# A change to a kernel

A Trainium2 kernel in raw Bass. Each change is traced through the code before it is run; then its result is given, and at the end why.

## The inputs

From the reference program:

~~~python
kernel_name = 'mk_conv_preact_d2_conv_nchw512_361ed1'
~~~

The reference program's inputs, by name, type and shape:

~~~text
x: float32 [8, 512, 32, 32]
L0_conv_Wqkv: float32 [512, 1536]
L0_conv_bqkv: float32 [1536]
L0_conv_Wout: float32 [512, 512]
L0_conv_bout: float32 [512]
L1_conv_ln_w: float32 [512]
L1_conv_ln_b: float32 [512]
L1_conv_wq: float32 [8, 64, 64]
L1_conv_wk: float32 [8, 64, 64]
L1_conv_wv: float32 [8, 64, 64]
L1_conv_w_out: float32 [512, 512]
L1_conv_b_out: float32 [512]
L1_conv_off_dw_w: float32 [64, 1, 6, 6]
L1_conv_off_dw_b: float32 [64]
L1_conv_off_pw_w: float32 [2, 64]
L1_conv_cpb_w1: float32 [128, 2]
L1_conv_cpb_b1: float32 [128]
L1_conv_cpb_w2: float32 [128, 128]
L1_conv_cpb_b2: float32 [128]
L1_conv_cpb_w3: float32 [1, 128]
L1_conv_cpb_b3: float32 [1]
~~~

## The kernel

This version passes the check below. Parts that the changes do not touch are left out, as marked.

~~~python
from contextlib import ExitStack
import concourse.bass as bass
from concourse import mybir
ALU = mybir.AluOpType
ACT = mybir.ActivationFunctionType
F32 = mybir.dt.float32
F32R = mybir.dt.float32r
BF16 = mybir.dt.bfloat16
AX = mybir.AxisListType
P = 128
B, C, HW = 8, 512, 1024
CT = C // P
HEADS, D = 8, 64
PAIRS = HEADS // 2
KT = HW // P
TILES = HEADS * KT
GROUP_TILES = 8
WIN = 16
PX = 64
PTS = 4
PXT = HW // P
GN_EPS, LN_EPS = 1e-5, 1e-6
UNITS = WIN * PTS // 2
ROWS = 7
SEG = WIN * PTS * C // 4
QSTEP, KSTEP = 4, 5
def ring_uses():
    names = [("v", n) for n in range(4)] + [("q", 0), ("k", 0), ("s", 0), ("s", 1)]
    for m in range(TILES):
        if m + 2 < TILES:
            names.append(("s", m + 2))
        if m // 16 + 1 < PAIRS and m % 16 == QSTEP:
            names.append(("q", m // 16 + 1))
        if m // 16 + 1 < PAIRS and m % 16 == KSTEP:
            names.append(("k", m // 16 + 1))
    names += [("o0", n) for n in range(CT)]
    names += [("tp", n) for n in range(4)] + [("tc", n) for n in range(CT)] + [("lq", n) for n in range(CT)]
    names += [("kv", 0), ("kvp", 0), ("sim", 0)]
    names += [("h2", n) for n in range(UNITS)] + [("bt", 0)]
    names += [("at", n) for n in range(CT)] + [("av", n) for n in range(CT)] + [("o1", n) for n in range(CT)]
    return {name: n for n, name in enumerate(names)}
USE = ring_uses()
assert len(USE) % 2 == 0
RING_PER = len(USE) // 2
DVE_STEPS = 39
def build(nc, x, wqkv, bqk, bv, wo0, bo0, lnw, lnb, wqT, wkT, wvT, woT, bo1, dww, dwb, pwT,
          w1T, b1, w2T, b2, w3c, b3, c_ident, c_gavg, c_gxy, c_grid, out):
    with ExitStack() as ctx:
        def sb(name, shape, dt=F32):
            return ctx.enter_context(nc.sbuf_tensor(name, shape, dt))
        def sem(name):
            return ctx.enter_context(nc.semaphore(name))
        W = sb("w_qkv", [P, CT, 3 * C])
        WO0 = sb("w_out0", [P, CT, C])
        WO1 = sb("w_out1", [P, CT, C])
        WQB = sb("wq_blocks", [P, CT, P])
        WKB = sb("wk_blocks", [P, CT, P])
        WVB = sb("wv_blocks", [P, CT, P])
        BQK = sb("b_qk", [P, 8])
        VB = sb("b_v", [P, C])
        BO0 = sb("b_out0", [P, CT])
        BO1 = sb("b_out1", [P, CT])
        LNW = sb("ln_w", [P, C])
        LNB = sb("ln_b", [P, C])
        CW = sb("conv_w", [P, 36])
        CB = sb("conv_b", [P, 1])
        PWZ = sb("off_pw", [P, 4])
# ... lines 68 to 77 left out
        IDENT = sb("ident", [P, P])
        GAVG = sb("group_average", [P, P])
        GXY = sb("point_grid", [64, 16])
        GRID = sb("pixel_grid", [64, 16])
        NEGHALF = sb("neg_half", [P, 8])
        ONES = sb("ones", [P, SEG * 4 // P], BF16)
        X = sb("x_image", [P, CT, HW])
        QK = sb("qk_stacks", [P, 2, 3, 2, HW], F32R)
        arena = sb("arena", [P, 19456])
        V = arena[:, 0:4096].rearrange("p (t c) -> p t c", c=C)
        PB = arena[:, 4096:7168].rearrange("p (n k) -> p n k", n=3)
        PT = arena[:, 7168:15360].rearrange("p (h t q) -> p h t q", h=2, t=KT)
        OT = arena[:, 15360:19456].rearrange("p (t q) -> p t q", t=CT)
        A = arena[:, 0:4096].rearrange("p (t q) -> p t q", t=CT)
        XP = arena[:, 4096:8192].rearrange("p (t c) -> p t c", t=PXT)
        OL = arena[:, 4096:8192].rearrange("p (t q) -> p t q", t=CT)
        Q1 = arena[:, 8192:12288].rearrange("p (t q) -> p t q", t=CT)
        AZ = arena[:, 8192:12288]
        RR = arena[:, 12288:16384].bitcast(BF16)
        PROD = arena[:, 12288:15488].rearrange("p (n e) -> p n e", n=2)
        YS = arena[:, 12288:14336].rearrange("p (n q) -> p n q", n=2)
        H2 = arena[:, 16384:19456].rearrange("p (n q) -> p n q", n=3)
        E = arena[0:64, 16384:17920].bitcast(BF16).rearrange("p (b c) -> p b c", b=6)
        LNI = arena[0:64, 18432:18688].rearrange("p (a b) -> p a b", a=2)
        LNO = arena[0:64, 18688:18944].rearrange("p (a b) -> p a b", a=2)
        HAT = arena[0:64, 18944:19072].rearrange("p (a b) -> p a b", b=8)
        BSR = arena[:, 16384:16896]
        BS = arena[:, 16896:17152].rearrange("p (b t e) -> p b t e", b=PXT, t=CT)
        XR = PB
        H1H = QK[:, 0, 0]
        H1L = QK[:, 0, 1]
        PAUSE = sb("pause_dve", [P, 1])
        POOL_PAUSE = sb("pause_pool", [P, 1])
        PW = sb("pixel_weights", [P, C])
        BNS = sb("bn_stats", [P, CT, 2, 6])
        GST = sb("channel_stats", [P, CT, 2])
        GSS = sb("group_stats", [P, CT, 2])
        SQ = sb("mean_squares", [P, CT])
        GVE = sb("group_var", [P, CT])
        GRS = sb("group_rstd", [P, CT])
        LVE = sb("ln_var", [P, PXT])
        LRS = sb("ln_rstd", [P, PXT])
        LNS = sb("ln_bn", [P, PXT, 6])
        LMV = sb("ln_mean_var", [P, PXT, 2])
        NM = sb("neg_max", [P, TILES])
        SS = sb("exp_sums", [P, TILES])
        RC = sb("recips", [P, GROUP_TILES])
        RT = sb("recips_T", [GROUP_TILES, P])
        RB = sb("recips_b", [P, 512])
        T4 = sb("conv_sums", [P, 256])
        TG = sb("conv_gelu", [P, CT, 64])
        OFF = sb("offsets", [64, 16])
        VXY = sb("vgrid", [64, 16])
        IXY = sb("sample_xy", [64, 16])
        WT = sb("pixel_weights_T", [P, PXT, CT, 16])
        KV = sb("sampled", [P, CT, 64])
        KZ = sb("k_blocks", [P, CT, WIN, 8])
        VZ = sb("v_blocks", [P, CT, P])
        FP = sb("log_parts", [64, 3, P], BF16)
        FR = sb("log_rest", [64, P])
        SM = sb("sim", [P, PXT * CT, 8])
        SMX = sb("sim_max", [P, 64])
        SMS = sb("sim_sum", [P, 64])
        BIG = ctx.enter_context(nc.psum_tensor("big", [P, 2, HW], F32))
        TB = ctx.enter_context(nc.psum_tensor("turned", [P, 2, 512], F32))
        OB = ctx.enter_context(nc.psum_tensor("out_acc", [P, 512], F32))
        MB = ctx.enter_context(nc.psum_tensor("misc", [P, 512], F32))
        rows_dram = nc.dram_tensor("mlp_rows", [ROWS, WIN * PTS * C], BF16).ap()
        w1_dram = nc.dram_tensor("mlp_w1_dram", [3, ROWS, P], BF16).ap()
        zeroed = sem("zeroed")
# ... lines 148 to 153 left out
        free = [sem("ring_free0"), sem("ring_free1")]
# ... lines 155 to 160 left out
        q_hi = sem("q_hi")
        k_hi = sem("k_hi")
        dup = sem("dup")
        mx = sem("mx")
        t_full = [sem("turned_full0"), sem("turned_full1")]
        t_free = [sem("turned_free0"), sem("turned_free1")]
        av_full = sem("av_full")
        ot_done = sem("ot_done")
        rc_done = sem("rc_done")
        rc_turned = sem("rc_turned")
        rt_done = sem("rt_done")
        rb_full = sem("rb_full")
        rb_done = sem("rb_done")
# ... lines 174 to 199 left out
        y_out = [sem("y_out0"), sem("y_out1")]
        dve_step = sem("dve_step")
        pool_step = sem("pool_step")
        def slot(name):
            return BIG[:, USE[name] % 2]
        def wait_full(eng, name, i):
            eng.wait_ge(full[USE[name] % 2], i * RING_PER + USE[name] // 2 + 1)
        def wait_free(eng, name, i):
            eng.wait_ge(free[USE[name] % 2], i * RING_PER + USE[name] // 2 + 1)
        def wait_emptied(eng, name, i):
            eng.wait_ge(free[USE[name] % 2], i * RING_PER + USE[name] // 2 + 2)
        def filled(ins, name):
            ins.then_inc(full[USE[name] % 2], 1)
        def freed(ins, name):
            ins.then_inc(free[USE[name] % 2], 1)
        def az_window(w):
            at = AZ[w * 64:(w + 1) * 64, w * 4:w * 4 + 1]
            return bass.AP(at.tensor, at.offset, [[at.ap[0][0], 64], [C + 8, PXT], [64, 8], [1, 4]])
        block = ctx.enter_context(nc.Block())
        @block.sync
        def _(sp):
# ... lines 221 to 231 left out
            for dst, src in loads:
                sp.dma_start(dst, src).then_inc(w_in, 16)
            sp.wait_ge(zeroed, 1)
            padded = [(W3Z[:, 31:32], w3c)]
            for h in range(2):
# ... lines 237 to 240 left out
            for dst, src in padded:
                sp.dma_start(dst, src).then_inc(w_in, 16)
            assert len(loads) + len(padded) == N_LOADS
            sp.wait_ge(w1_split, 1)
            for j in range(3):
                sp.dma_start(w1_dram[:, 2 * j:2 * j + 2].rearrange("i c m -> c i m"),
                             WB1P[0:2]).then_inc(w1_out, 16)
            sp.dma_start(w1_dram[:, 6:7].rearrange("i c m -> c i m"), WB1P[2:3]).then_inc(w1_out, 16)
            sp.dma_start(rows_dram[6].rearrange("(p n) -> p n", p=P), ONES[:]).then_inc(w1_out, 16)
            sp.wait_ge(w1_out, 16 * 5)
            for s in range(4):
                sp.dma_start(W1R[32 * s:32 * s + 3 * ROWS], w1_dram.rearrange("i b m -> (i b) m")).then_inc(w1_in, 16)
            with sp.Fori(0, B) as i:
                xi = x[i].rearrange("(t p) n -> p t n", p=P)
                yi = out[i].rearrange("(t p) n -> p t n", p=P)
                assert USE[("o1", CT - 1)] == len(USE) - 1
                sp.wait_ge(free[1], i * RING_PER + 1)
                sp.dma_start(X[:], xi).then_inc(x_in, 16)
                for p in range(PAIRS):
                    wait_emptied(sp, ("k", p), i)
                    for part in (1, 2):
                        for h in range(2):
                            own, other = slice(64 * h, 64 * h + 64), slice(64 - 64 * h, 128 - 64 * h)
                            sp.dma_start(QK[other, p % 2, part, h].bitcast(F32),
                                         QK[own, p % 2, part, h].bitcast(F32)).then_inc(dup, 16)
                sp.wait_ge(t_full[1], i * TILES + TILES + 3)
                for t in range(CT):
                    if t >= 2:
                        wait_emptied(sp, ("o0", t - 2), i)
                    sp.dma_start(XR[:, t % 2], xi[:, t]).then_inc(xr_in[t % 2], 16)
                sp.wait_ge(e_done, i + 1)
                sp.dma_start(rows_dram[0:6].rearrange("b (p n) -> p b n", p=64), E).then_inc(rows_out, 16)
                sp.wait_ge(rows_out, i * 16 + 16)
                for s in range(4):
                    for d in range(3):
                        sp.dma_start(RR[32 * s + ROWS * d:32 * s + ROWS * d + ROWS],
                                     rows_dram[:, SEG * s:SEG * (s + 1)]).then_inc(rows_in, 16)
                for t in range(CT):
                    wait_emptied(sp, ("o1", t), i)
                    sp.dma_start(yi[:, t], YS[:, t % 2]).then_inc(y_out[t % 2], 16)
            for s in range(2):
                sp.wait_ge(y_out[s], 16 * B * CT // 2 + 16)
        @block.gpsimd
        def _(pool):
            pool.memset(NEGHALF[:], -0.5).then_inc(pool_step, 1)
            pool.wait_ge(pool_step, 1)
            with pool.Fori(0, B) as i:
                def rstd(dst, src, n, ready, done, k):
                    pool.wait_ge(ready, k)
                    pool.tensor_tensor(dst, src, NEGHALF[:, 0:n], ALU.pow).then_inc(done, 1)
                rstd(GRS[:], GVE[:], CT, gn_var, gn_rstd, i * 2 + 1)
                rstd(GRS[:], GVE[:], CT, gn_var, gn_rstd, i * 2 + 2)
# ... lines 293 to 297 left out
        def _(pe):
            def project(name, i, weights, n0, moving):
                wait_free(pe, name, i)
                for n in range(2):
                    for k in range(CT):
                        mm = pe.matmul(slot(name)[:, 512 * n:512 * n + 512], weights[:, k, n0:n0 + P],
                                       moving[:, k, 512 * n:512 * n + 512], start=(k == 0), stop=(k == CT - 1))
                filled(mm, name)
            def scores(m, i):
                p, hf, h, j = m // 16, m // 8 % 2, m // 4 % 2, m % 4
                wait_free(pe, ("s", m), i)
                if m % 16 == 0:
                    pe.wait_ge(dup, (i * PAIRS + p + 1) * 64)
                q0 = 512 * hf + 128 * j
                for n in range(2):
                    for part in (1, 2):
                        mm = pe.matmul(slot(("s", m))[:, 512 * n:512 * n + 512], QK[:, p % 2, 0, h, q0:q0 + P],
                                       QK[:, p % 2, part, h, 512 * n:512 * n + 512],
                                       start=(part == 1), stop=(part == 2))
                filled(mm, ("s", m))
            def turn(m, i):
                wait_emptied(pe, ("s", m), i)
                for half in range(2):
                    pe.wait_ge(t_free[half], i * TILES + m + 1)
                    for k in range(4):
                        kt = 4 * half + k
                        mm = pe.transpose(TB[:, half, k * P:(k + 1) * P], PB[:, m % 3, kt * P:(kt + 1) * P], IDENT[:])
                    mm.then_inc(t_full[half], 1)
            def value_product(g, i):
                p = g // 2
                pe.wait_ge(t_free[0], i * TILES + 8 * g + 9)
                pe.wait_ge(t_free[1], i * TILES + 8 * g + 9)
                pe.wait_ge(ot_done, i * 8 + g + 1)
                for kt in range(KT):
                    for h in range(2):
                        hc = (2 * p + h) * D
                        mm = pe.matmul(OB[D * h:D * h + D, :], V[:, kt, hc:hc + D], PT[:, h, kt],
                                       start=(kt == 0), stop=(kt == KT - 1))
                mm.then_inc(av_full, 1)
                pe.wait_ge(rc_done, i * 8 + g + 1)
                pe.transpose(MB[0:8, 0:P], RC[:], IDENT[:]).then_inc(rc_turned, 1)
            def spread_recips(g, i):
                pe.wait_ge(rt_done, i * 8 + g + 1)
                for j in range(4):
                    for h in range(2):
                        row = 4 * h + j
                        mm = pe.matmul(MB[D * h:D * h + D, P * j:P * (j + 1)],
                                       IDENT[0:8, row:row + 1].broadcast_to([8, D]), RT[:],
                                       start=(j == 0), stop=True, skip_group_check=True)
                mm.then_inc(rb_full, 1)
# ... lines 348 to 350 left out
            with pe.Fori(0, B) as i:
# ... lines 352 to 365 left out
                scores(0, i)
                scores(1, i)
                for m in range(TILES):
                    turn(m, i)
                    if m + 2 < TILES:
                        scores(m + 2, i)
                    nxt = m // 16 + 1
                    if nxt < PAIRS and m % 16 == QSTEP:
                        project(("q", nxt), i, W, P * nxt, X)
                    if nxt < PAIRS and m % 16 == KSTEP:
                        project(("k", nxt), i, W, C + P * nxt, X)
                    if m % 8 == 0 and m:
                        value_product(m // 8 - 1, i)
                    if m % 8 == 1 and m > 1:
                        spread_recips(m // 8 - 1, i)
                value_product(7, i)
                spread_recips(7, i)
                pe.wait_ge(ot_done, i * 8 + 9)
# ... lines 384 to 443 left out
                def mlp1(u):
                    if u:
                        pe.wait_ge(h1_done, i * UNITS + u)
                    for w in range(2):
                        row = 2 * u + w
                        s, o = row // 16, row % 16 * 512
                        rows = slice(32 * s, 32 * s + 3 * ROWS)
                        mm = pe.matmul(TB[:, w], W1R[rows], RR[rows, o:o + 512], start=True, stop=True)
                    mm.then_inc(h1_full, 1)
                def mlp2(u):
                    wait_free(pe, ("h2", u), i)
                    pe.wait_ge(h1_done, i * UNITS + u + 1)
                    ops = ((W2H, H1H), (W2H, H1L), (W2L, H1H))
                    for n, (w, h) in enumerate(ops):
                        for c in range(2):
                            mm = pe.matmul(slot(("h2", u))[:, 512 * c:512 * c + 512], w[:],
                                           h[:, u % 2, 512 * c:512 * c + 512], start=(n == 0), stop=(n == 2))
                    filled(mm, ("h2", u))
                def mlp3(v):
                    wait_emptied(pe, ("h2", 2 * v), i)
                    wait_emptied(pe, ("h2", 2 * v + 1), i)
                    for j in range(4):
                        mm = pe.matmul(OB[32 * j:32 * j + 32, :], W3Z[:, 31 - v:63 - v],
                                       H2[:, (2 * v + j // 2) % 3, 512 * (j % 2):512 * (j % 2) + 512],
                                       start=(v == 0), stop=(v == WIN - 1), skip_group_check=True)
                    mm.then_inc(l3_done, 1)
# ... lines 470 to 502 left out
        def _(act):
            with act.Fori(0, B) as i:
                def high(name, part, first, p, done):
                    wait_full(act, (name, p), i)
                    for h in range(2):
                        rows = slice(64 * h, 64 * h + 64)
                        a = act.activation(QK[rows, p % 2, part, h], slot((name, p))[rows], ACT.Identity,
                                           bias=BQK[rows, first + p:first + p + 1])
                    a.then_inc(done, 1)
                def exp(m):
                    act.wait_ge(mx, i * TILES + m + 1)
                    act.wait_ge(t_full[1], i * TILES + m + 1)
                    freed(act.activation(PB[:, m % 3], slot(("s", m)), ACT.Exp, bias=NM[:, m:m + 1],
                                         accum_out=SS[:, m:m + 1]), ("s", m))
                def copy_turned(m):
                    act.wait_ge(t_full[0], i * TILES + m + 1)
                    if m % 8 == 0 and m:
                        act.wait_ge(av_full, i * 8 + m // 8)
                    h, j = m // 4 % 2, m % 4
                    act.activation(PT[:, h, 0:4, P * j:P * j + P], TB[:, 0].rearrange("p (k q) -> p k q", k=4),
                                   ACT.Copy).then_inc(t_free[0], 1)
                def copy_recips(g):
                    act.wait_ge(rc_turned, i * 8 + g + 1)
                    act.activation(RT[:], MB[0:8, 0:P], ACT.Copy).then_inc(rt_done, 1)
                def copy_spread(g):
                    act.wait_ge(rb_full, i * 8 + g + 1)
                    act.activation(RB[:], MB[:], ACT.Copy).then_inc(rb_done, 1)
                high("q", 0, 0, 0, q_hi)
                high("k", 1, 4, 0, k_hi)
                for m in range(-1, TILES):
                    if m + 1 < TILES:
                        exp(m + 1)
                    if m >= 0:
                        copy_turned(m)
                        nxt = m // 16 + 1
                        if nxt < PAIRS and m % 16 == QSTEP:
                            high("q", 0, 0, nxt, q_hi)
                        if nxt < PAIRS and m % 16 == KSTEP:
                            high("k", 1, 4, nxt, k_hi)
                        if m % 8 == 0 and m:
                            copy_recips(m // 8 - 1)
                        if m % 8 == 1 and m > 1:
                            copy_spread(m // 8 - 1)
                copy_recips(7)
                copy_spread(7)
# ... lines 548 to 560 left out
                act.wait_ge(off_full, i + 1)
                act.activation(OFF[:], MB[0:64, 0:16], ACT.Tanh).then_inc(off_done, 1)
                act.wait_ge(log_in, i + 1)
                act.activation(LNO.rearrange("p a b -> p (a b)"), LNI.rearrange("p a b -> p (a b)"),
                               ACT.Ln, bias=1.0).then_inc(log_out, 1)
                def relu1(u):
                    act.wait_ge(h1_full, i * UNITS + u + 1)
                    if u >= 2:
                        wait_full(act, ("h2", u - 2), i)
                    act.activation(H1H[:, u % 2], TB[:].rearrange("p s n -> p (s n)"), ACT.Relu).then_inc(h1_hi, 1)
                relu1(0)
                for u in range(UNITS):
# ... lines 573 to 579 left out
                act.wait_ge(l3_done, i * WIN + WIN)
                act.activation(BSR, OB[:], ACT.Identity, bias=B3[:, 0:1]).then_inc(bsr_done, 1)
                act.wait_ge(sm_in, i + 1)
                act.activation(SM[:].rearrange("p a b -> p (a b)"), SM[:].rearrange("p a b -> p (a b)"),
                               ACT.Exp).then_inc(sm_exp, 1)
                for t in (0, 2):
                    wait_full(act, ("at", t), i)
# ... lines 587 to 593 left out
        def _(dve):
# ... lines 595 to 597 left out
            for s in (free[0], free[1], t_free[0], t_free[1], ot_done):
                dve.sem_inc(s, 1)
            dve.sem_inc(t_full[1], 3)
# ... lines 601 to 604 left out
            def setup(ins):
                steps[0] += 1
                ins.then_inc(dve_step, 1)
                dve.wait_ge(dve_step, steps[0])
# ... lines 609 to 615 left out
            setup(dve.tensor_copy(W2H[:], W2[:]))
            dve.tensor_tensor(W2L[:], W2[:], W2H[:].bitcast(F32), ALU.subtract).then_inc(w_ready, 1)
            first = steps[0]
            with dve.Fori(0, B) as i:
                n_steps = [0]
                def link(ins):
                    n_steps[0] += 1
                    ins.then_inc(dve_step, 1)
                    dve.wait_ge(dve_step, i * DVE_STEPS + first + n_steps[0])
                def group_stats(k):
                    for t in range(CT):
                        for s in range(2):
                            ins = dve.bn_stats(BNS[:, t, s], X[:, t, 512 * s:512 * s + 512])
                    link(ins)
                    dve.memset(PAUSE[:], 0.0)
                    for t in range(CT):
                        ins = dve.bn_aggr(GST[:, t], BNS[:, t].rearrange("p s e -> p (s e)"))
                    link(ins)
                    link(dve.tensor_tensor(SQ[:], GST[:, :, 0], GST[:, :, 0], ALU.mult))
                    dve.tensor_tensor(GST[:, :, 1], GST[:, :, 1], SQ[:], ALU.add).then_inc(gn_in, 1)
                    dve.wait_ge(gn_sum, i * 2 + k + 1)
                    link(dve.tensor_copy(GSS[:].rearrange("p t s -> p (t s)"), MB[:, 0:8]))
                    link(dve.tensor_tensor(SQ[:], GSS[:, :, 0], GSS[:, :, 0], ALU.mult))
                    link(dve.tensor_tensor(GVE[:], GSS[:, :, 1], SQ[:], ALU.subtract))
                    dve.tensor_scalar(GVE[:], GVE[:], 0.0, GN_EPS, ALU.max, ALU.add).then_inc(gn_var, 1)
                    dve.wait_ge(gn_rstd, i * 2 + k + 1)
                def low(name, part, first_b, p, hi):
                    dve.wait_ge(hi, i * PAIRS + p + 1)
                    wait_full(dve, (name, p), i)
                    for h in range(2):
                        own, other = slice(64 * h, 64 * h + 64), slice(64 - 64 * h, 128 - 64 * h)
                        dst = QK[other, p % 2, 0, h] if name == "q" else QK[own, p % 2, 2, h]
                        ins = dve.scalar_tensor_tensor(out=dst, in0=slot((name, p))[own],
                                                       scalar=BQK[own, first_b + p:first_b + p + 1],
                                                       in1=QK[own, p % 2, part, h].bitcast(F32),
                                                       op0=ALU.add, op1=ALU.subtract)
                    freed(ins, (name, p))
                def row_max(m):
                    wait_full(dve, ("s", m), i)
                    dve.tensor_reduce(NM[:, m:m + 1], slot(("s", m)), AX.X, ALU.max, negate=True).then_inc(mx, 1)
                def copy_turned(m):
                    dve.wait_ge(t_full[1], i * TILES + m + 4)
                    if m % 8 == 0 and m:
                        dve.wait_ge(av_full, i * 8 + m // 8)
                    h, j = m // 4 % 2, m % 4
                    dve.tensor_copy(PT[:, h, 4:8, P * j:P * j + P], TB[:, 1].rearrange("p (k q) -> p k q", k=4))\
                        .then_inc(t_free[1], 1)
                def recips(g):
                    for m in (8 * g + 6, 8 * g + 7):
                        wait_emptied(dve, ("s", m), i)
                    dve.reciprocal(RC[:], SS[:, 8 * g:8 * g + 8]).then_inc(rc_done, 1)
                def outputs(g):
                    dve.wait_ge(rb_done, i * 8 + g + 1)
                    dve.wait_ge(av_full, i * 8 + g + 1)
                    dve.tensor_tensor(OT[:, g // 2, 512 * (g % 2):512 * (g % 2) + 512], OB[:], RB[:], ALU.mult)\
                        .then_inc(ot_done, 1)
# ... lines 672 to 681 left out
                low("k", 1, 4, 0, k_hi)
                for m in range(-1, TILES):
                    if m + 1 < TILES:
                        row_max(m + 1)
                    if m >= 0:
                        if m % 8 == 0 and m:
                            recips(m // 8 - 1)
                        copy_turned(m)
                        nxt = m // 16 + 1
                        if nxt < PAIRS and m % 16 == QSTEP + 1:
                            low("q", 0, 0, nxt, q_hi)
                        if nxt < PAIRS and m % 16 == KSTEP + 1:
                            low("k", 1, 4, nxt, k_hi)
                        if m % 8 == 2 and m > 2:
                            outputs(m // 8 - 1)
                recips(7)
                outputs(7)
# ... lines 699 to 719 left out
                link(ins)
                dve.tensor_scalar(LVE[:], LMV[:, :, 1], LN_EPS, None, ALU.add).then_inc(ln_var, 1)
                dve.wait_ge(ln_rstd, i + 1)
                for r in range(PXT):
# ... lines 724 to 732 left out
                for s in range(2):
                    dve.wait_ge(y_out[s], i * 32 + 16)
                for n in range(4):
                    oy, ox = n // 2, n % 2
# ... lines 737 to 806 left out
                def low1(u):
                    dve.wait_ge(h1_hi, i * UNITS + u + 1)
                    dve.scalar_tensor_tensor(out=H1L[:, u % 2], in0=TB[:].rearrange("p s n -> p (s n)"), scalar=0.0,
                                             in1=H1H[:, u % 2].bitcast(F32), op0=ALU.max, op1=ALU.subtract)\
                        .then_inc(h1_done, 1)
# ... lines 812 to 855 left out
N_LOADS = 22 + 9
def windowed(ap):
    return ap.rearrange("p (a b y x) -> p a y b x", a=4, b=4, y=8)
def raster(ap):
    return ap.rearrange("p (a y b x) -> p a y b x", a=4, y=8, b=4)
def kernel(**inputs):
# ... lines 862 to 865 left out
    def tiles(a):
        return np.ascontiguousarray(a.reshape(-1, P).T)
    part = np.arange(P)
    group = (part[:, None] // 16 == part[None, :] // 16).astype(np.float32) / 16
    pt = np.arange(64) % PTS
    gxy = np.tile(np.stack([pt % 2, pt // 2], 1), (1, 8)).astype(np.float32)
# ... lines 872 to 904 left out
    args = {n: nc.dram_tensor(f"in_{n}", a.shape, F32, kind="ExternalInput").ap() for n, a in arrays.items()}
    args["out"] = nc.dram_tensor("out", (B, C, HW), F32, kind="ExternalOutput").ap()
# ... lines 907 to 910 left out
~~~

## The check

Each version is built for the chip and then run in the instruction-level simulator with its race detector on. The run must end, and the outputs must be finite and agree with the reference within bounds. A version can fail by a data race, a semaphore race, a deadlock, NaN or inf, wrong values, a read of memory that it has not written, or a refusal by the build. The simulator fills memory that was never written with NaN and refuses most reads of bytes that still belong to an earlier tile. The race detector takes semaphore waits and drains, with what follows from them, as order. Queue order serves between TensorE's matmuls and transposes, except in the row-tile case below; on another engine it does not order a compute instruction's write after an earlier compute instruction's read, whatever the distance. It also counts as data races, when nothing orders them, two engines on one PSUM bank and 32-partition quadrant, reads included; two matmuls from different row tiles of one tiling mode into one bank and quadrant; and two Pool instructions in which different Q7 cores both read or both write the same 16 partitions, the cores being counted from each operand's start partition. A wait on an engine's compute instruction covers its earlier compute instructions. Most reads of SBUF or PSUM bytes last written under another tensor's name are refused, padding included.

## Change 1, to the kernel above

~~~diff
--- before.py
+++ after.py
@@ -14,7 +14,6 @@
 PAIRS = HEADS // 2
 KT = HW // P
 TILES = HEADS * KT
-GROUP_TILES = 8
 WIN = 16
 PX = 64
 PTS = 4
@@ -23,16 +22,13 @@
 UNITS = WIN * PTS // 2
 ROWS = 7
 SEG = WIN * PTS * C // 4
-QSTEP, KSTEP = 4, 5
+STEPS = PAIRS * KT
+PIECES = 4
+def piece_of(n):
+    p, j = n // KT + 1, n % KT
+    return (p, j // 2, j % 2) if p < PAIRS else None
 def ring_uses():
-    names = [("v", n) for n in range(4)] + [("q", 0), ("k", 0), ("s", 0), ("s", 1)]
-    for m in range(TILES):
-        if m + 2 < TILES:
-            names.append(("s", m + 2))
-        if m // 16 + 1 < PAIRS and m % 16 == QSTEP:
-            names.append(("q", m // 16 + 1))
-        if m // 16 + 1 < PAIRS and m % 16 == KSTEP:
-            names.append(("k", m // 16 + 1))
+    names = [("v", n) for n in range(4)] + [("q", 0), ("k", 0)] + [("s", m) for m in range(TILES)]
     names += [("o0", n) for n in range(CT)]
     names += [("tp", n) for n in range(4)] + [("tc", n) for n in range(CT)] + [("lq", n) for n in range(CT)]
     names += [("kv", 0), ("kvp", 0), ("sim", 0)]
@@ -82,12 +78,12 @@
         NEGHALF = sb("neg_half", [P, 8])
         ONES = sb("ones", [P, SEG * 4 // P], BF16)
         X = sb("x_image", [P, CT, HW])
-        QK = sb("qk_stacks", [P, 2, 3, 2, HW], F32R)
-        arena = sb("arena", [P, 19456])
+        QK = sb("qk_halves", [P, 2, 4, HW], F32R)
+        arena = sb("arena", [P, 20480])
         V = arena[:, 0:4096].rearrange("p (t c) -> p t c", c=C)
-        PB = arena[:, 4096:7168].rearrange("p (n k) -> p n k", n=3)
-        PT = arena[:, 7168:15360].rearrange("p (h t q) -> p h t q", h=2, t=KT)
-        OT = arena[:, 15360:19456].rearrange("p (t q) -> p t q", t=CT)
+        PB = arena[:, 4096:8192].rearrange("p (n k) -> p n k", n=4)
+        PT = arena[:, 8192:16384].rearrange("p (b h t q) -> p b h t q", b=2, h=2, t=KT)
+        OT = arena[:, 16384:20480].rearrange("p (t q) -> p t q", t=CT)
         A = arena[:, 0:4096].rearrange("p (t q) -> p t q", t=CT)
         XP = arena[:, 4096:8192].rearrange("p (t c) -> p t c", t=PXT)
         OL = arena[:, 4096:8192].rearrange("p (t q) -> p t q", t=CT)
@@ -104,8 +100,8 @@
         BSR = arena[:, 16384:16896]
         BS = arena[:, 16896:17152].rearrange("p (b t e) -> p b t e", b=PXT, t=CT)
         XR = PB
-        H1H = QK[:, 0, 0]
-        H1L = QK[:, 0, 1]
+        H1H = QK[:, 0, 0:2]
+        H1L = QK[:, 0, 2:4]
         PAUSE = sb("pause_dve", [P, 1])
         POOL_PAUSE = sb("pause_pool", [P, 1])
         PW = sb("pixel_weights", [P, C])
@@ -121,9 +117,8 @@
         LMV = sb("ln_mean_var", [P, PXT, 2])
         NM = sb("neg_max", [P, TILES])
         SS = sb("exp_sums", [P, TILES])
-        RC = sb("recips", [P, GROUP_TILES])
-        RT = sb("recips_T", [GROUP_TILES, P])
-        RB = sb("recips_b", [P, 512])
+        RC = sb("recips", [P, 2, 4])
+        RB = sb("recips_b", [P, 2, 256])
         T4 = sb("conv_sums", [P, 256])
         TG = sb("conv_gelu", [P, CT, 64])
         OFF = sb("offsets", [64, 16])
@@ -144,6 +139,7 @@
         MB = ctx.enter_context(nc.psum_tensor("misc", [P, 512], F32))
         rows_dram = nc.dram_tensor("mlp_rows", [ROWS, WIN * PTS * C], BF16).ap()
         w1_dram = nc.dram_tensor("mlp_w1_dram", [3, ROWS, P], BF16).ap()
+        rc_dram = nc.dram_tensor("recips_dram", [2, 4, P], F32).ap()
         zeroed = sem("zeroed")
         w_in = sem("w_in")
         w1_out = sem("w1_out")
@@ -160,17 +156,17 @@
         xn = sem("xn")
         q_hi = sem("q_hi")
         k_hi = sem("k_hi")
-        dup = sem("dup")
         mx = sem("mx")
-        t_full = [sem("turned_full0"), sem("turned_full1")]
+        t_full = sem("turned_full")
         t_free = [sem("turned_free0"), sem("turned_free1")]
+        piece_full = sem("piece_full")
+        piece_hi = sem("piece_hi")
+        piece_free = sem("piece_free")
         av_full = sem("av_full")
         ot_done = sem("ot_done")
         rc_done = sem("rc_done")
-        rc_turned = sem("rc_turned")
-        rt_done = sem("rt_done")
-        rb_full = sem("rb_full")
-        rb_done = sem("rb_done")
+        rc_out = [sem("rc_out0"), sem("rc_out1")]
+        rb_in = [sem("rb_in0"), sem("rb_in1")]
         xr_in = [sem("xr_in0"), sem("xr_in1")]
         gnorm = sem("gnorm")
         ln_var = sem("ln_var")
@@ -256,14 +252,19 @@
                 assert USE[("o1", CT - 1)] == len(USE) - 1
                 sp.wait_ge(free[1], i * RING_PER + 1)
                 sp.dma_start(X[:], xi).then_inc(x_in, 16)
-                for p in range(PAIRS):
-                    wait_emptied(sp, ("k", p), i)
-                    for part in (1, 2):
-                        for h in range(2):
-                            own, other = slice(64 * h, 64 * h + 64), slice(64 - 64 * h, 128 - 64 * h)
-                            sp.dma_start(QK[other, p % 2, part, h].bitcast(F32),
-                                         QK[own, p % 2, part, h].bitcast(F32)).then_inc(dup, 16)
-                sp.wait_ge(t_full[1], i * TILES + TILES + 3)
+                for u in range(STEPS // 2):
+                    b, k = u % 2, u // 2
+                    sp.wait_ge(rc_done, i * 16 + u + 1)
+                    sp.dma_start(rc_dram[b].rearrange("m q -> q m"), RC[:, b], allow_slow_non_contiguous=True)\
+                        .then_inc(rc_out[b], 16)
+                    sp.wait_ge(rc_out[b], i * 128 + 16 * k + 16)
+                    if u >= 2:
+                        sp.wait_ge(ot_done, i * 16 + u - 1)
+                    for h in range(2):
+                        sp.dma_start(RB[D * h:D * h + D, b],
+                                     rc_dram[b, 2 * h:2 * h + 2].rearrange("m q -> (m q)").partition_broadcast(D))\
+                            .then_inc(rb_in[b], 16)
+                sp.wait_ge(t_full, i * TILES + TILES)
                 for t in range(CT):
                     if t >= 2:
                         wait_emptied(sp, ("o0", t - 2), i)
@@ -303,48 +304,55 @@
                         mm = pe.matmul(slot(name)[:, 512 * n:512 * n + 512], weights[:, k, n0:n0 + P],
                                        moving[:, k, 512 * n:512 * n + 512], start=(k == 0), stop=(k == CT - 1))
                 filled(mm, name)
-            def scores(m, i):
-                p, hf, h, j = m // 16, m // 8 % 2, m // 4 % 2, m % 4
-                wait_free(pe, ("s", m), i)
-                if m % 16 == 0:
-                    pe.wait_ge(dup, (i * PAIRS + p + 1) * 64)
-                q0 = 512 * hf + 128 * j
-                for n in range(2):
-                    for part in (1, 2):
-                        mm = pe.matmul(slot(("s", m))[:, 512 * n:512 * n + 512], QK[:, p % 2, 0, h, q0:q0 + P],
-                                       QK[:, p % 2, part, h, 512 * n:512 * n + 512],
-                                       start=(part == 1), stop=(part == 2))
-                filled(mm, ("s", m))
-            def turn(m, i):
-                wait_emptied(pe, ("s", m), i)
-                for half in range(2):
-                    pe.wait_ge(t_free[half], i * TILES + m + 1)
-                    for k in range(4):
-                        kt = 4 * half + k
-                        mm = pe.transpose(TB[:, half, k * P:(k + 1) * P], PB[:, m % 3, kt * P:(kt + 1) * P], IDENT[:])
-                    mm.then_inc(t_full[half], 1)
-            def value_product(g, i):
-                p = g // 2
-                pe.wait_ge(t_free[0], i * TILES + 8 * g + 9)
-                pe.wait_ge(t_free[1], i * TILES + 8 * g + 9)
-                pe.wait_ge(ot_done, i * 8 + g + 1)
+            def scores(n, i):
+                p, j = n // KT, n % KT
+                for h in range(2):
+                    wait_free(pe, ("s", 2 * n + h), i)
+                if j == 0 and p:
+                    pe.wait_ge(piece_free, (i * 3 + p) * PIECES + 1)
+                for c in range(2):
+                    for a, b in ((0, 2), (0, 3), (1, 2)):
+                        for h in range(2):
+                            rows = slice(D * h, D * h + D)
+                            mm = pe.matmul(slot(("s", 2 * n + h))[:, 512 * c:512 * c + 512],
+                                           QK[rows, p % 2, a, P * j:P * j + P],
+                                           QK[rows, p % 2, b, 512 * c:512 * c + 512],
+                                           start=(b == 2 and a == 0), stop=(a == 1))
+                            if c == 1 and a == 1:
+                                filled(mm, ("s", 2 * n + h))
+            def turn(n, h, i):
+                wait_emptied(pe, ("s", 2 * n + h), i)
+                if h:
+                    pe.wait_ge(t_free[0], i * STEPS + n + 1)
+                else:
+                    pe.wait_ge(t_free[1], i * STEPS + n + 1)
                 for kt in range(KT):
+                    mm = pe.transpose(TB[:, kt // 4, kt % 4 * P:kt % 4 * P + P],
+                                      PB[:, 2 * h + n % 2, kt * P:(kt + 1) * P], IDENT[:])
+                mm.then_inc(t_full, 1)
+            def value_product(u, half, i):
+                p = u // 4
+                if half == 0:
+                    pe.wait_ge(t_free[0], i * STEPS + 2 * u + 2)
+                    pe.wait_ge(t_free[1], i * STEPS + 2 * u + 3)
+                    pe.wait_ge(ot_done, i * 16 + u + 1)
+                for kt in range(4 * half, 4 * half + 4):
                     for h in range(2):
                         hc = (2 * p + h) * D
-                        mm = pe.matmul(OB[D * h:D * h + D, :], V[:, kt, hc:hc + D], PT[:, h, kt],
+                        mm = pe.matmul(OB[D * h:D * h + D, 0:256], V[:, kt, hc:hc + D], PT[:, u % 2, h, kt],
                                        start=(kt == 0), stop=(kt == KT - 1))
-                mm.then_inc(av_full, 1)
-                pe.wait_ge(rc_done, i * 8 + g + 1)
-                pe.transpose(MB[0:8, 0:P], RC[:], IDENT[:]).then_inc(rc_turned, 1)
-            def spread_recips(g, i):
-                pe.wait_ge(rt_done, i * 8 + g + 1)
-                for j in range(4):
-                    for h in range(2):
-                        row = 4 * h + j
-                        mm = pe.matmul(MB[D * h:D * h + D, P * j:P * (j + 1)],
-                                       IDENT[0:8, row:row + 1].broadcast_to([8, D]), RT[:],
-                                       start=(j == 0), stop=True, skip_group_check=True)
-                mm.then_inc(rb_full, 1)
+                if half == 1:
+                    mm.then_inc(av_full, 1)
+            def piece(n, i):
+                p, which, half = piece_of(n)
+                weights, c = (0, C)[which // 2], 512 * (which % 2)
+                if half == 0:
+                    pe.wait_ge(piece_free, (i * 3 + p - 1) * PIECES + which + 1)
+                for k in (2 * half, 2 * half + 1):
+                    mm = pe.matmul(MB[:], W[:, k, weights + P * p:weights + P * p + P], X[:, k, c:c + 512],
+                                   start=(k == 0), stop=(k == CT - 1))
+                if half == 1:
+                    mm.then_inc(piece_full, 1)
             pe.wait_ge(w_in, 16 * N_LOADS)
             pe.wait_ge(w_ready, 1)
             pe.wait_ge(w1_in, 64)
@@ -363,24 +371,21 @@
                     filled(mm, ("v", n))
                 project(("q", 0), i, W, 0, X)
                 project(("k", 0), i, W, C, X)
+                wait_emptied(pe, ("q", 0), i)
+                wait_emptied(pe, ("k", 0), i)
                 scores(0, i)
-                scores(1, i)
-                for m in range(TILES):
-                    turn(m, i)
-                    if m + 2 < TILES:
-                        scores(m + 2, i)
-                    nxt = m // 16 + 1
-                    if nxt < PAIRS and m % 16 == QSTEP:
-                        project(("q", nxt), i, W, P * nxt, X)
-                    if nxt < PAIRS and m % 16 == KSTEP:
-                        project(("k", nxt), i, W, C + P * nxt, X)
-                    if m % 8 == 0 and m:
-                        value_product(m // 8 - 1, i)
-                    if m % 8 == 1 and m > 1:
-                        spread_recips(m // 8 - 1, i)
-                value_product(7, i)
-                spread_recips(7, i)
-                pe.wait_ge(ot_done, i * 8 + 9)
+                for n in range(STEPS):
+                    if n + 1 < STEPS:
+                        scores(n + 1, i)
+                    turn(n, 0, i)
+                    if n >= 2:
+                        value_product(n // 2 - 1, n % 2, i)
+                    turn(n, 1, i)
+                    if piece_of(n):
+                        piece(n, i)
+                for half in range(2):
+                    value_product(STEPS // 2 - 1, half, i)
+                pe.wait_ge(ot_done, i * 16 + 17)
                 for t in range(CT):
                     project(("o0", t), i, WO0, P * t, OT)
                 pe.wait_ge(gn_in, i * 2 + 2)
@@ -504,47 +509,41 @@
             with act.Fori(0, B) as i:
                 def high(name, part, first, p, done):
                     wait_full(act, (name, p), i)
-                    for h in range(2):
-                        rows = slice(64 * h, 64 * h + 64)
-                        a = act.activation(QK[rows, p % 2, part, h], slot((name, p))[rows], ACT.Identity,
-                                           bias=BQK[rows, first + p:first + p + 1])
-                    a.then_inc(done, 1)
-                def exp(m):
+                    act.activation(QK[:, p % 2, part], slot((name, p)), ACT.Identity,
+                                   bias=BQK[:, first + p:first + p + 1]).then_inc(done, 1)
+                def high_piece(n):
+                    p, which, _ = piece_of(n)
+                    c, first = 512 * (which % 2), 4 * (which // 2)
+                    act.wait_ge(piece_full, (i * 3 + p - 1) * PIECES + which + 1)
+                    act.activation(QK[:, p % 2, 2 * (which // 2), c:c + 512], MB[:], ACT.Identity,
+                                   bias=BQK[:, first + p:first + p + 1]).then_inc(piece_hi, 1)
+                def exp(n, h):
+                    m = 2 * n + h
                     act.wait_ge(mx, i * TILES + m + 1)
-                    act.wait_ge(t_full[1], i * TILES + m + 1)
-                    freed(act.activation(PB[:, m % 3], slot(("s", m)), ACT.Exp, bias=NM[:, m:m + 1],
+                    if n >= 2:
+                        act.wait_ge(t_full, i * TILES + m - 3)
+                    freed(act.activation(PB[:, 2 * h + n % 2], slot(("s", m)), ACT.Exp, bias=NM[:, m:m + 1],
                                          accum_out=SS[:, m:m + 1]), ("s", m))
-                def copy_turned(m):
-                    act.wait_ge(t_full[0], i * TILES + m + 1)
-                    if m % 8 == 0 and m:
-                        act.wait_ge(av_full, i * 8 + m // 8)
-                    h, j = m // 4 % 2, m % 4
-                    act.activation(PT[:, h, 0:4, P * j:P * j + P], TB[:, 0].rearrange("p (k q) -> p k q", k=4),
-                                   ACT.Copy).then_inc(t_free[0], 1)
-                def copy_recips(g):
-                    act.wait_ge(rc_turned, i * 8 + g + 1)
-                    act.activation(RT[:], MB[0:8, 0:P], ACT.Copy).then_inc(rt_done, 1)
-                def copy_spread(g):
-                    act.wait_ge(rb_full, i * 8 + g + 1)
-                    act.activation(RB[:], MB[:], ACT.Copy).then_inc(rb_done, 1)
+                def copy_turned(n):
+                    act.wait_ge(t_full, i * TILES + 2 * n + 1)
+                    if n % 2 == 0 and n >= 4:
+                        act.wait_ge(av_full, i * 16 + n // 2 - 1)
+                    j = n % 2
+                    act.activation(PT[:, n // 2 % 2, 0, :, P * j:P * j + P],
+                                   TB[:].rearrange("p s (k q) -> p (s k) q", k=4), ACT.Copy).then_inc(t_free[0], 1)
                 high("q", 0, 0, 0, q_hi)
-                high("k", 1, 4, 0, k_hi)
-                for m in range(-1, TILES):
-                    if m + 1 < TILES:
-                        exp(m + 1)
-                    if m >= 0:
-                        copy_turned(m)
-                        nxt = m // 16 + 1
-                        if nxt < PAIRS and m % 16 == QSTEP:
-                            high("q", 0, 0, nxt, q_hi)
-                        if nxt < PAIRS and m % 16 == KSTEP:
-                            high("k", 1, 4, nxt, k_hi)
-                        if m % 8 == 0 and m:
-                            copy_recips(m // 8 - 1)
-                        if m % 8 == 1 and m > 1:
-                            copy_spread(m // 8 - 1)
-                copy_recips(7)
-                copy_spread(7)
+                high("k", 2, 4, 0, k_hi)
+                for h in range(2):
+                    exp(0, h)
+                for s in range(2):
+                    act.wait_ge(y_out[s], i * 32 + 16)
+                for n in range(STEPS):
+                    copy_turned(n)
+                    if n + 1 < STEPS:
+                        for h in range(2):
+                            exp(n + 1, h)
+                    if piece_of(n) and n % 2:
+                        high_piece(n)
                 for n in range(4):
                     wait_full(act, ("tp", n), i)
                     freed(act.activation(XP[:, 2 * n:2 * n + 2].rearrange("p b c -> p (b c)"), slot(("tp", n)),
@@ -595,9 +594,8 @@
             for t in (WQB, WKB, WVB, PWZ, W3Z, WT, KZ, VZ, PW):
                 dve.memset(t[:], 0.0)
             dve.memset(ONES[:], 1.0).then_inc(zeroed, 1)
-            for s in (free[0], free[1], t_free[0], t_free[1], ot_done):
+            for s in (free[0], free[1], t_free[1], piece_free, ot_done):
                 dve.sem_inc(s, 1)
-            dve.sem_inc(t_full[1], 3)
             for s in (y_out[0], y_out[1]):
                 dve.sem_inc(s, 16)
             dve.wait_ge(w_in, 16 * N_LOADS)
@@ -640,35 +638,42 @@
                     dve.tensor_scalar(GVE[:], GVE[:], 0.0, GN_EPS, ALU.max, ALU.add).then_inc(gn_var, 1)
                     dve.wait_ge(gn_rstd, i * 2 + k + 1)
                 def low(name, part, first_b, p, hi):
-                    dve.wait_ge(hi, i * PAIRS + p + 1)
+                    dve.wait_ge(hi, i + 1)
                     wait_full(dve, (name, p), i)
-                    for h in range(2):
-                        own, other = slice(64 * h, 64 * h + 64), slice(64 - 64 * h, 128 - 64 * h)
-                        dst = QK[other, p % 2, 0, h] if name == "q" else QK[own, p % 2, 2, h]
-                        ins = dve.scalar_tensor_tensor(out=dst, in0=slot((name, p))[own],
-                                                       scalar=BQK[own, first_b + p:first_b + p + 1],
-                                                       in1=QK[own, p % 2, part, h].bitcast(F32),
-                                                       op0=ALU.add, op1=ALU.subtract)
-                    freed(ins, (name, p))
+                    freed(dve.scalar_tensor_tensor(out=QK[:, p % 2, part + 1], in0=slot((name, p)),
+                                                   scalar=BQK[:, first_b + p:first_b + p + 1],
+                                                   in1=QK[:, p % 2, part].bitcast(F32),
+                                                   op0=ALU.add, op1=ALU.subtract), (name, p))
+                def low_piece(n):
+                    p, which, _ = piece_of(n)
+                    c, first_b, part = 512 * (which % 2), 4 * (which // 2), 2 * (which // 2)
+                    dve.wait_ge(piece_hi, (i * 3 + p - 1) * PIECES + which + 1)
+                    dve.scalar_tensor_tensor(out=QK[:, p % 2, part + 1, c:c + 512], in0=MB[:],
+                                             scalar=BQK[:, first_b + p:first_b + p + 1],
+                                             in1=QK[:, p % 2, part, c:c + 512].bitcast(F32),
+                                             op0=ALU.add, op1=ALU.subtract).then_inc(piece_free, 1)
                 def row_max(m):
                     wait_full(dve, ("s", m), i)
                     dve.tensor_reduce(NM[:, m:m + 1], slot(("s", m)), AX.X, ALU.max, negate=True).then_inc(mx, 1)
-                def copy_turned(m):
-                    dve.wait_ge(t_full[1], i * TILES + m + 4)
-                    if m % 8 == 0 and m:
-                        dve.wait_ge(av_full, i * 8 + m // 8)
-                    h, j = m // 4 % 2, m % 4
-                    dve.tensor_copy(PT[:, h, 4:8, P * j:P * j + P], TB[:, 1].rearrange("p (k q) -> p k q", k=4))\
-                        .then_inc(t_free[1], 1)
-                def recips(g):
-                    for m in (8 * g + 6, 8 * g + 7):
-                        wait_emptied(dve, ("s", m), i)
-                    dve.reciprocal(RC[:], SS[:, 8 * g:8 * g + 8]).then_inc(rc_done, 1)
-                def outputs(g):
-                    dve.wait_ge(rb_done, i * 8 + g + 1)
-                    dve.wait_ge(av_full, i * 8 + g + 1)
-                    dve.tensor_tensor(OT[:, g // 2, 512 * (g % 2):512 * (g % 2) + 512], OB[:], RB[:], ALU.mult)\
-                        .then_inc(ot_done, 1)
+                def copy_turned(n):
+                    dve.wait_ge(t_full, i * TILES + 2 * n + 2)
+                    if n % 2 == 0 and n >= 4:
+                        dve.wait_ge(av_full, i * 16 + n // 2 - 1)
+                    j = n % 2
+                    dve.tensor_copy(PT[:, n // 2 % 2, 1, :, P * j:P * j + P],
+                                    TB[:].rearrange("p s (k q) -> p (s k) q", k=4)).then_inc(t_free[1], 1)
+                def recips(u):
+                    for h in range(2):
+                        wait_emptied(dve, ("s", 4 * u + 2 + h), i)
+                    if u >= 2:
+                        dve.wait_ge(rc_out[u % 2], i * 128 + 16 * (u // 2))
+                    dve.reciprocal(RC[:, u % 2].rearrange("p (h j) -> p h j", h=2),
+                                   SS[:, 4 * u:4 * u + 4].rearrange("p (j h) -> p h j", h=2)).then_inc(rc_done, 1)
+                def outputs(u):
+                    dve.wait_ge(rb_in[u % 2], i * 256 + 32 * (u // 2) + 32)
+                    dve.wait_ge(av_full, i * 16 + u + 1)
+                    dve.tensor_tensor(OT[:, u // 4, 256 * (u % 4):256 * (u % 4) + 256], OB[:, 0:256], RB[:, u % 2],
+                                      ALU.mult).then_inc(ot_done, 1)
                 dve.wait_ge(x_in, i * 16 + 16)
                 group_stats(0)
                 for t in range(CT):
@@ -679,23 +684,21 @@
                     freed(dve.tensor_tensor(V[:, 2 * n:2 * n + 2], slot(("v", n)).rearrange("p (s c) -> p s c", s=2),
                                             VB[:].unsqueeze(1).broadcast_to([P, 2, C]), ALU.add), ("v", n))
                 low("q", 0, 0, 0, q_hi)
-                low("k", 1, 4, 0, k_hi)
-                for m in range(-1, TILES):
-                    if m + 1 < TILES:
-                        row_max(m + 1)
-                    if m >= 0:
-                        if m % 8 == 0 and m:
-                            recips(m // 8 - 1)
-                        copy_turned(m)
-                        nxt = m // 16 + 1
-                        if nxt < PAIRS and m % 16 == QSTEP + 1:
-                            low("q", 0, 0, nxt, q_hi)
-                        if nxt < PAIRS and m % 16 == KSTEP + 1:
-                            low("k", 1, 4, nxt, k_hi)
-                        if m % 8 == 2 and m > 2:
-                            outputs(m // 8 - 1)
-                recips(7)
-                outputs(7)
+                low("k", 2, 4, 0, k_hi)
+                for h in range(2):
+                    row_max(h)
+                for n in range(STEPS):
+                    if n + 1 < STEPS:
+                        for h in range(2):
+                            row_max(2 * n + 2 + h)
+                    if n % 2:
+                        recips(n // 2)
+                        if n >= 3:
+                            outputs(n // 2 - 1)
+                    copy_turned(n)
+                    if piece_of(n) and n % 2:
+                        low_piece(n)
+                outputs(STEPS // 2 - 1)
                 for t in range(CT):
                     wait_full(dve, ("o0", t), i)
                     dve.wait_ge(xr_in[t % 2], i * 32 + 16 * (t // 2) + 16)
~~~

### Trace

1. Hunks in diff order.
 - Constants: `GROUP_TILES`, `QSTEP`, `KSTEP` go; `STEPS = PAIRS * KT`, `PIECES`, `piece_of` arrive. `ring_uses` keeps only q0 and k0 and has s0..s63 in a row.
 - Buffers: `QK` becomes [P,2,4,HW]; the arena grows to 20480; `PB` has 4 slots, `PT` two buffers, and `OT` moves; `H1H`/`H1L` are re-sliced; `RC` is [P,2,4], `RB` [P,2,256]; `RT` goes; `rc_dram` is new.
 - Semaphores: `dup`, `rc_turned`, `rt_done`, `rb_full`, `rb_done` go; `t_full` becomes single; `piece_*`, `rc_out`, `rb_in` are new.
 - SP: the QK duplication goes; reciprocals travel through DRAM into `RB`.
 - PE: `scores` works on 64-row halves, `turn` and `value_product` are rewritten, `piece` (bank MB) is new, and the loop is rewritten.
 - ACT: `high_piece`, `exp(n,h)`, `copy_turned(n)`, new `y_out` waits.
 - DVE: initial increments, `low_piece`, `recips`, `outputs`, the loop.

2. Constants. KT = 1024//128 = 8, PAIRS = 4, STEPS = 32, TILES = 64. The ring list has 4+2+64 = 70 names, then 4 o0, 12 for tp/tc/lq, 3, 32 h2, 1 bt and 12 more, 134 in all. That is even, RING_PER = 67, and ("o1",3) is index 133, slot 1, as the SP wait on `free[1]` needs. s0 is index 6, so head h always uses slot h. Later names move by 6, so their parity stays.

3. Space and shapes. `QK` falls from 12288 to 8192 words per partition while the arena gains 1024, so the total shrinks. `PT` 8192:16384 and `OT` 16384:20480 fit. `TB[:].rearrange("p s (k q) -> p (s k) q", k=4)` gives [P,8,128], matching `PT[:, b, h, :, 128 cols]`. `RB[D*h:D*h+D, b]` is [64,256], as is the broadcast of two 128-element rows. The `RC` order (h j) agrees with `rc_dram[b, 2*h:2*h+2]`.

4. Do the 64-row matmuls put two row tiles in one bank? Rows 0-63 (h=0) write slot 0, banks 0 and 1 of BIG. Rows 64-127 write slot 1, the next two banks. The group order (0,2),(0,3),(1,2) starts at the first and stops at the last. `slot(("s", 2 * n + h))` keeps the row tiles apart.

5. First entry, i=0. s0 waits `free[0]` ≥ 4: initial 1, v0, v2, q0. s1 waits likewise with k0. `low` now waits `hi` ≥ i+1, and each of `q_hi` and `k_hi` gets one increment per image. These agree.

6. TB. `turn(n,0)` waits `t_free[1]` ≥ n+1, initial 1, hence DVE's copy of n-1. `turn(n,1)` waits `t_free[0]` ≥ n+1, initial 0, hence ACT's copy of n. ACT copies at `t_full` ≥ 2n+1 and DVE at 2n+2. The two readers never meet on TB's banks. `exp(n,h)` rewrites a PB slot after `t_full` ≥ 2(n-2)+h+1, exactly the turn of the same slot two steps earlier.

7. Is the SP wait on `ot_done` one short? At u=2 it asks for 1, which the initial increment already meets, while `outputs(0)` still has to read `RB[:,0]`. However, SP also waits `rc_done` ≥ 3 from `recips(2)`, which DVE runs at n=5, after `outputs(0)` at n=3. A wait on that instruction covers the earlier read, so no race follows. `rb_in[b]` receives two DMAs of 16 per use, and `outputs` waits for the full 32·(u//2)+32, in line with the Trainium skill's DMA page, which says only the full increment means that all data has landed.

8. OB and `PT`. `value_product(0,0)` at n=2 waits `t_free[0]` ≥ 2 and `t_free[1]` ≥ 3, so both copies of n=0 and n=1. Half 1 runs at n=3 and raises `av_full`. DVE's `outputs(0)` at n=3 needs only that; PE reaches it through `turn(3,0)`, whose `t_free[1]` ≥ 4 came from `copy_turned(2)`. No cycle there. `PT` buffer 0 is rewritten at n=4 after `av_full` ≥ 1.

9. Pieces, first trips. `piece(0)` (p=1, which 0, half 0) waits `piece_free` ≥ 1, the initial increment. `piece(1)` is half 1 and raises `piece_full`. ACT `high_piece(1)` raises `piece_hi`; DVE `low_piece(1)` raises `piece_free` to 2. `piece(2)` waits for 2. After n=3 the count becomes 3, after n=5 it becomes 4. ACT reads MB before DVE does, and PE's next write follows DVE, so MB has no bank conflict.

10. Is the set for pair 1 finished before the first read of it? `scores` says `if j == 0 and p: pe.wait_ge(piece_free, (i * 3 + p) * PIECES + 1)`. For step 8 of image 0, p=1 and j=0, so the wait is for 5. The initial 1 plus four pieces makes 5, a correct count. The question is when PE meets it. The PE loop begins `if n + 1 < STEPS: scores(n + 1, i)`, and `piece(n, i)` comes last. `scores(8)` is therefore issued in the trip n=7, ahead of `piece(7)`.

11. Piece for n=7: `piece_of(7)` is p = 1, j = 7, which 3, half 1. That is the half carrying `mm.then_inc(piece_full, 1)` for the fourth piece. Trip n=6 issued only `piece(6)`, half 0 of which 3, with no increment. Thus when PE stands at `scores(8)`:
 - `piece_full` is 3 (from n=1, 3, 5), so `high_piece(7)`, which waits for (0+0)·4+3+1 = 4, cannot run;
 - `low_piece(7)` waits `piece_hi` ≥ 4 and cannot run;
 - `piece_free` is 1+3 = 4, below 5.
 PE waits for an increment that depends on its own later `piece(7)`.

12. Can another increment supply the fifth? `piece_free` is raised only by the initial `dve.sem_inc(s, 1)` loop and by `low_piece`, called at odd n with a piece. DVE in its trip n=7 first calls `row_max(16)`, which waits for s16 from the blocked `scores(8)`. ACT, after `exp(7,·)`, enters `copy_turned(7)` and waits `t_full` ≥ 15, from `turn(7,0)`, also behind PE's wait. SP waits for `rc_done` from `recips(3)`, behind `row_max(16)`. All stop. The omitted lines cannot move `piece(7)` ahead of `scores(8)`, since the PE attention loop is printed whole.

13. Remaining places. RC reuse waits `rc_out` at 16·(u//2), matched by eight DMAs per buffer per image. XR loads wait `t_full` ≥ i·64+64, covering every PB read. Both lie past the stop or close.

14. Weighing. No race or refusal appears before the stop in the printed lines; the `RB` worry closed through `rc_done`. The cycle in steps 10-12 is met on every schedule, in the first image, at the boundary between pairs 0 and 1. The forecast is a deadlock at `pe.wait_ge(piece_free, 5)`.

Verdict before the run: it deadlocks (chance of passing: 2 in 100).

### Result

The version deadlocked.

~~~text
DeadlockException: Deadlock detected!
simulate(): machine quiescent with 33 timeline(s) still parked — deadlock:
  core 0 I-143: parked on SemWait { wait: SyncWait { sync_type: semaphore, id: 127, ant_name: Some("rc_done"), wait_mode: sem_ge_reg, wait_value: None, wait_reg: Some("SP_tmp_140") }, receive_overhead_ns: 0 }
  core 0 I-3072: parked on SemWait { wait: SyncWait { sync_type: semaphore, id: 119, ant_name: Some("turned_full"), wait_mode: sem_ge_reg, wait_value: None, wait_reg: Some("Activation_tmp_3061") }, receive_overhead_ns: 8 }
  core 0 I-332: parked on SemWait { wait: SyncWait { sync_type: semaphore, id: 113, ant_name: Some("gn_var"), wait_mode: sem_ge_reg, wait_value: None, wait_reg: Some("Pool_tmp_329") }, receive_overhead_ns: 35 }
  core 0 I-3993: parked on SemWait { wait: SyncWait { sync_type: semaphore, id: 106, ant_name: Some("ring_full0"), wait_mode: sem_ge_reg, wait_value: None, wait_reg: Some("DVE_tmp_3990") }, receive_overhead_ns: 7 }
  core 0 I-813: parked on SemWait { wait: SyncWait { sync_type: semaphore, id: 124, ant_name: Some("piece_free"), wait_mode: sem_ge_reg, wait_value: None, wait_reg: Some("PE_tmp_810") }, receive_overhead_ns: 29 }
[cut]
~~~

## Trying a fix

Steps 10-12 found it: I-813 parks on `piece_free` at `scores(8)`; the `ring_full0`, `turned_full` and `rc_done` waits follow as step 12 says. Moving `piece(7)` alone falls short: `high_piece(7)` and `low_piece(7)` must also precede each engine's step-8 dependents. The message is cut.

~~~diff
--- before.py
+++ after.py
@@ -376,4 +376,6 @@
                 scores(0, i)
                 for n in range(STEPS):
+                    if piece_of(n):
+                        piece(n, i)
                     if n + 1 < STEPS:
                         scores(n + 1, i)
@@ -382,6 +384,4 @@
                         value_product(n // 2 - 1, n % 2, i)
                     turn(n, 1, i)
-                    if piece_of(n):
-                        piece(n, i)
                 for half in range(2):
                     value_product(STEPS // 2 - 1, half, i)
@@ -539,10 +539,10 @@
                     act.wait_ge(y_out[s], i * 32 + 16)
                 for n in range(STEPS):
+                    if piece_of(n) and n % 2:
+                        high_piece(n)
                     copy_turned(n)
                     if n + 1 < STEPS:
                         for h in range(2):
                             exp(n + 1, h)
-                    if piece_of(n) and n % 2:
-                        high_piece(n)
                 for n in range(4):
                     wait_full(act, ("tp", n), i)
@@ -689,4 +689,6 @@
                     row_max(h)
                 for n in range(STEPS):
+                    if piece_of(n) and n % 2:
+                        low_piece(n)
                     if n + 1 < STEPS:
                         for h in range(2):
@@ -697,6 +699,4 @@
                             outputs(n // 2 - 1)
                     copy_turned(n)
-                    if piece_of(n) and n % 2:
-                        low_piece(n)
                 outputs(STEPS // 2 - 1)
                 for t in range(CT):
~~~

In trip 7, `piece(7)`, `high_piece(7)` and `low_piece(7)` now need only earlier trips, so `piece_free` reaches 5 before `scores(8)` needs it; trips 15 and 23 likewise reach 9 and 13. No count or buffer changes, and MB still passes from PE to ACT to DVE and back. The remaining risk is a later race or a wrong value that the first stop hid, likely in left-out lines; the printed waits close. Chance of passing: 83 in 100.

The patched version passed the check.

The run confirms that the five hunks together remove the stop; none was tested alone, and the patched version was not run on a chip. The patch cures the fault. At the last step of each of the first three pairs, PE still waits in `scores` for ACT and DVE before it issues that step's turns. By the printed waits, moving `scores`, `row_max` and `exp` for the next step behind the pieces at the trip's end would also remove the cycle; that was not run. The forecast's "need only earlier trips" is false: `high_piece(7)` needs `piece(7)`, and `low_piece(7)` needs `high_piece(7)`, within the trip.

## Why change 1 failed

The rule that decides the case is that an engine that waits on a semaphore issues nothing behind that wait. Before the change, the next pair's `project` calls stood at `QSTEP` and `KSTEP`, 4 and 5, of each 16-step pair, with `high` in the same trips and `low` one trip later, long before the next pair's first `scores`.

A chip would hang as well: the Trainium skill's page on hangs lists an unsatisfiable set of semaphore waits as a cause. Not run.

The trace in hindsight. The trace's forecast was right, and steps 10 to 12 decided it; their recount holds.

Step 8 is false where it says that DVE's `outputs(0)` at n=3 "needs only that", meaning `av_full`: it first waits `rb_in[0]` ≥ 32, which SP supplies after `recips(0)` at n=1. Its finding of no cycle there still stands.

Step 7's doubt about `RB` closes in the code through `rc_done` ≥ 3, and those lines stand unchanged in the patched version, which passed.

To carry over. When work is split into pieces spread over a software-pipelined loop, check at each boundary that the last piece is issued before the prefetching wait that needs it, and that its consumers on the other engines also run before waits that depend on that prefetch.
